# A change to a kernel

A Trainium2 kernel in raw Bass for eight cores. Each change is traced through the code before it is run; then its result is given, and at the end why.

## The inputs

From the reference program:

~~~python
kernel_name = 'mk_macaron_d2_jaxref_r4_1ac6cd'
~~~

The reference program's inputs, by name, type and shape, before any split over the cores:

~~~text
L0_attn_x: float32 [2, 2048, 256]
L0_attn_norm1_w: float32 [256]
L0_attn_norm2_w: float32 [256]
L0_attn_in_proj_w: float32 [1280, 256]
L0_attn_out_proj_w: float32 [256, 256]
L0_attn_fc_w: float32 [1024, 256]
L0_attn_proj_w: float32 [256, 1024]
L0_ffn_gamma: float32 [256]
L0_ffn_beta: float32 [256]
L0_ffn_w_q: float32 [2048, 256]
L0_ffn_keys: float32 [8, 64, 2, 128]
L0_ffn_key_in: float32 [4096, 256]
L0_ffn_key_out: float32 [4096, 256]
L1_attn_wq: float32 [16, 256, 16]
L1_attn_bq: float32 [16, 1, 16]
L1_attn_wk: float32 [16, 256, 16]
L1_attn_bk: float32 [16, 1, 16]
L1_attn_wv: float32 [16, 256, 16]
L1_attn_bv: float32 [16, 1, 16]
L1_attn_wo: float32 [256, 256]
L1_attn_bo: float32 [256]
L1_ffn_gate_W: float32 [256, 8]
L1_ffn_gate_b: float32 [8]
L1_ffn_expert_W: float32 [8, 256, 256]
L1_ffn_expert_b: float32 [8, 256]
~~~

## The kernel

This version passes the check below. Parts that the changes do not touch are left out, as marked.

~~~python
from contextlib import ExitStack
import numpy as np
import concourse.bass as bass
from concourse import mybir
F32 = mybir.dt.float32
F16 = mybir.dt.float16
BF16 = mybir.dt.bfloat16
U32 = mybir.dt.uint32
U16 = mybir.dt.uint16
ALU = mybir.AluOpType
ACT = mybir.ActivationFunctionType
AX_X = mybir.AxisListType.X
P = 128
D = 256
DH = D // P
LN_EPS = 1e-5
def wait_count(eng, sem, count):
    if count > 0:
        eng.wait_ge(sem, count)
# ... lines 20 to 53 left out
def row_statistics(c, st, NT, mean, rstd, var_eps=None, x=None, x_in=None):
    Q = NT // 4
    w = [c.sb(f"rows_w{i}", [P, NT]) for i in range(4)]
# ... lines 57 to 61 left out
    def statistics(dve):
        for t in range(NT if x_in is not None else 0):
# ... lines 64 to 67 left out
        m0, v0, m1, v1 = (st[:, 0:NT, k] for k in (1, 2, 4, 5))
# ... lines 69 to 97 left out
def peer_ffn(nc, name, x, st, ident, ident16, NALL, NT, w, yT_dram, keys_dram, x_in=None):
    gamma, beta, w_q, keysT, key_inT, key_out = w
    H, K, NK, KD = 8, 8, 64, 128
    NE = NK * NK
    NJ = NE // P
    JG = 4
    NG = NJ // JG
    HK = H * K
    S = 2 * H * NK
    HM = P // 4
    NB = 4
    MQ = P // 2 // NB
    WS = 4096.0
    KS = 64.0
# ... lines 112 to 118 stand in the diff
        keyout = c.sb("keyout", [P, 2, NJ * D], F16)
# ... lines 120 to 126 stand in the diff
            sp.dma_start(yTp[:, u % RT].rearrange("p q h n -> p (q h n)"), yT_dram[u, :, :]).then_inc(y_in[u % RT], 16)
        keys_there, keys_kept = c.sem("keys_there"), c.sem("keys_kept")
        PIECES = NALL // 2
        PIECE = NJ * D // PIECES
        assert DH * NE == NJ * D
        def piece_of(buf, part, i):
            return buf[:, part, i * PIECE:(i + 1) * PIECE]
        KEYS = tuple((buf, which, part) for which, buf in enumerate((keyin, keyout)) for part in range(2))
        with Chip(nc, name + "a") as a:
# ... lines 136 to 139 left out
            RY = 4
# ... lines 141 to 166 left out
            KEPT = NT // 2
# ... lines 168 to 185 left out
            with nc.Block() as block:
                @block.sync
                def _(sp):
                    load_rows(sp)
                    loads(sp)
                    for i in range(PAIRS):
# ... lines 192 to 197 left out
                        if i == LEAD // 2 + RY - 1:
                            for u in range(LEAD):
# ... lines 200 to 222 left out
                def _(dve):
                    statistics(dve)
                    def y_pair(i, k):
                        wait_count(dve, transposed, i - RY + 1)
                        for a in range(2):
                            t = 2 * i + a
                            ins = dve.tensor_scalar(y[:, i % RY, a, :], tile_of(x, t), mean[:, one(t)], rstd[:, one(t)],
                                                    ALU.subtract, ALU.mult)
                        ins.then_inc(y_ready, 1)
                    def stats_pair(i, k):
                        dve.wait_ge(yT_ready, i + 1)
                        for h in range(DH):
                            st = bst[:, h, i, :]
                            ins = dve.bn_stats(st, yT[:, i % RY, h, :, :].rearrange("p a n -> p (a n)"))
                        ins.then_inc(stats_done, 1)
# ... lines 238 to 307 left out
                def _(act):
                    root(act)
                    def yT_pair(i, k):
# ... lines 311 to 314 left out
                        if i < KEPT:
                            act.activation(yTh[:, i % RY, 0].rearrange("p h a n -> p (h a n)"), psT[:, i % RY, :], ACT.Copy)
                        act.activation(yT[:, i % RY].rearrange("p h a n -> p (h a n)"), psT[:, i % RY, :], ACT.Copy
                                       ).then_inc(yT_ready, 1)
                        if SPLIT_KEYS:
                            act.wait_ge(keys_in[i % RAW], 16 * (i // RAW + 1))
                            act.activation(piece_of(keyin, 0, i), raw[:, i % RAW, :], ACT.Copy, scale=KS
# ... lines 322 to 324 left out
                    for n, pairs in enumerate(FOLDS):
                        pairs_of(act, FOLDS[n - 1] if n else 2, pairs, yT_pair)
                        act.wait_ge(folded, n + 1)
                        act.activation(wc[:, n // 2, (n % 2) * 512:(n % 2 + 1) * 512], psW[:, n % 2, :],
                                       ACT.Copy).then_inc(fold_copied, 1)
# ... lines 330 to 333 left out
                    for h in range(DH):
                        act.activation(wcp[:, 0, h, :], wc[:, h, :], ACT.Identity, scale=xscale[:, h:h + 1]
                                       ).then_inc(scaled_high, 1)
                    for n in range(2):
                        act.wait_ge(shift_done, n + 1)
                        act.activation(shift_high[:, n * 512:(n + 1) * 512], psW[:, n, :], ACT.Copy, scale=KS)
                        act.activation(shift_wide[:, n * 512:(n + 1) * 512], psW[:, n, :], ACT.Copy, scale=KS
                                       ).then_inc(shift_copied, 1)
        with Chip(nc, name + "b") as b:
# ... lines 343 to 359 left out
            NC = 4
            RUN = 4
            cat = b.sb("cat", [P, NC, 2, HK], F16)
            catT = b.sb("catT", [P, 2, NC, P // 2, RUN], F16)
            iota8 = b.sb("iota8", [P, K, 2 * HK], U16)
            iota128 = b.sb("iota128", [P, P], F16)
            spot = b.sb("spot", [P, HM, NJ], F16)
            left = b.sb("left", [P, 2, HM, P], F16)
            right = b.sb("right", [P, 2, 2, HM, NJ], F16)
            A = b.sb("A", [P, 2, NJ, P])
# ... lines 370 to 374 left out
            psA = b.ps("psA", [P, 2, 512])
# ... lines 376 to 378 left out
            sims_done, sim_copied, sim_used = (
                b.sem(n) for n in ("sims_done", "sim_copied", "sim_used"))
            expo_ready, ex_ready, cat_ready, cat_turned, catT_ready = (
                b.sem(n) for n in ("expo_ready", "ex_ready", "cat_ready", "cat_turned", "catT_ready"))
            factors_ready, built, A_ready = b.sem("factors_ready"), b.sem("built"), b.sem("A_ready")
            o_done, gelu_done, prod_ready, prod_used, x_added = (
                b.sem(n) for n in ("o_done", "gelu_done", "prod_ready", "prod_used", "x_added"))
            high_ready, rest_ready, parts_ready = b.sem("high_ready"), b.sem("rest_ready"), b.sem("parts_ready")
            vec_parts_ready = b.sem("vec_parts_ready")
            neg_ready, topf_ready = b.sem("neg_ready"), b.sem("topf_ready")
# ... lines 389 to 396 stand in the diff
                return range(first, first + SPLITS.get((t, g), 0) if SPLIT_KEYS else first)
            def run(eng, step):
                for t in range(-LEAD, NT):
                    step(t, t // 2)
            def has(t):
# ... lines 402 to 408 stand in the diff
                    eng.wait_ge(vec_parts_ready, len(VEC_LOWS) * t + VEC_LOWS.index(g) + 1)
                else:
                    eng.wait_ge(parts_ready, len(LOWS) * t + LOWS.index(g) + 1)
            def before(t, g, back):
                return divmod(NG * t + g - back, NG)
            with nc.Block() as block:
                @block.gpsimd
                def _(pool):
# ... lines 417 to 419 left out
                    def step(t, i, k=None):
                        for g in range(NG):
# ... lines 422 to 427 left out
                def _(sp):
                    def load_out_keys(i):
                        wait_count(sp, out_low, i - RING + 1)
                        src = key_out.rearrange("(c j) d -> c (j d)", j=NJ)
                        sp.dma_start(G[:, i % RING, :], src[:, i * PIECE:(i + 1) * PIECE]).then_inc(out_in[i % RING], 16)
                    def step(t, i, k=None):
                        k = t % 2 if k is None else k
                        u = t + LEAD
                        if has(u) and u >= LEAD:
                            wait_count(sp, o_done, NG * (u - RT + 1))
                            load_y(sp, u)
                        if SPLIT_KEYS and t == -LEAD:
# ... lines 440 to 450 left out
                def _(pe):
                    PASSES = ((0, 0), (0, 1), (1, 0))
                    def experts(t, g, k, i):
                        if g == 0:
                            pe.wait_ge(y_in[t % RT], 16 * (t // RT + 1))
# ... lines 456 to 459 left out
                        for j in range(JG):
                            for h in range(DH):
                                at = h * NE + (g * JG + j) * P
                                for n, (kp, yp) in enumerate(PASSES):
                                    mm = pe.matmul(bank(t, g)[:, j * P:(j + 1) * P], keyin[:, kp, at:at + P],
                                                   yTp[:, t % RT, yp, h, :], start=(j == 0 and h == 0 and n == 0),
                                                   stop=(g in VEC_LOWS and n == 2), skip_group_check=True)
                        mm.then_inc(o_done, 1)
                    def subtract(t, g):
                        if t == 0 and g == 0:
                            pe.wait_ge(neg_ready, 1)
                        pe.wait_ge(high_ready, NG * t + g + 1)
                        pe.matmul(bank(t, g), neg_ident[:], GP[:, g % RING, 0, :], start=False, stop=True,
                                  skip_group_check=True).then_inc(rest_ready, 1)
                    def combine(t, g, k):
# ... lines 475 to 479 left out
                        for j in range(JG):
                            jj = g * JG + j
                            for n, (gp, kp) in enumerate(PASSES):
                                mm = pe.matmul(psX[:, k, 0:D], GP[:, g % RING, gp, j * P:(j + 1) * P],
                                               keyout[:, kp, jj * D:(jj + 1) * D],
                                               start=(jj == 0 and n == 0), stop=(jj == NJ - 1 and n == 2))
                        mm.then_inc(prod_used, 1)
                    def build(u, q):
                        h = q // (NB // 2)
                        pe.wait_ge(factors_ready, 2 * u + h + 1)
                        wait_count(pe, A_ready, NB * u + q)
                        for n in range(MQ):
                            m = (q * MQ + n) % HM
                            for part in range(2):
                                for s in range(2):
                                    rows = slice(64 * s, 64 * s + 64)
                                    mm = pe.matmul(psA[:, s, n * NJ:(n + 1) * NJ], left[rows, h, m, :],
                                                   right[rows, h, part, m, :], start=(part == 0), stop=(part == 1))
                        mm.then_inc(built, 1)
# ... lines 499 to 505 stand in the diff
                                pe.matmul(psS[:], yTp[:, u % RT, yp, h, :], wcp[:, wp, h, cols],
                                          start=(h == 0 and n == 0), stop=False)
                        pe.matmul(psS[:], shift_rows[:], shift[:, cols], start=False, stop=True).then_inc(sims_done, 1)
# ... lines 509 to 515 stand in the diff
                        mm.then_inc(cat_turned, 1)
                    def step(t, i, k=None):
                        k = t % 2 if k is None else k
# ... lines 519 to 536 stand in the diff
                        combine(NT - 1, g, 1)
                @block.scalar
                def _(act):
                    def split_high(t, g):
                        for i in splits(t, g):
                            act.wait_ge(out_in[i % RING], 16 * (i // RING + 1))
                            act.activation(piece_of(keyout, 0, i), G[:, i % RING, :], ACT.Copy, scale=KS)
                            act.activation(G[:, i % RING, :], G[:, i % RING, :], ACT.Copy, scale=KS).then_inc(out_high, 1)
                    def high(t, g):
                        act.wait_ge(prod_ready, NG * t + g + 1)
                        wait_count(act, prod_used, NG * t + g - RING + 1)
                        act.activation(GP[:, g % RING, 0, :], bank(t, g), ACT.Copy).then_inc(high_ready, 1)
# ... lines 549 to 554 stand in the diff
                        for g in range(NG):
                            split_high(t, g)
                            if has(before(t, g, 2)[0]) and before(t, g, 2)[1] in LOWS:
                                low(*before(t, g, 2))
                            if t == 0 and g == 0 and SPLIT_KEYS:
                                act.wait_ge(out_low, PIECES)
                            if has(t):
                                act.wait_ge(o_done, NG * t + g + 1)
                                wait_count(act, prod_ready, NG * t + g - RING + 1)
                                act.activation(G[:, g % RING, :], bank(t, g), ACT.Gelu, scale=1 / KS
# ... lines 565 to 597 stand in the diff
                    run(act, step)
                    high(NT - 1, NG - 1)
                    low(NT - 1, NG - 2)
                    low(NT - 1, NG - 1)
                @block.vector
                def _(dve):
                    flat = lambda ap: ap.rearrange("p h k -> p (h k)")
                    def product(t, g, k):
                        dve.wait_ge(gelu_done, NG * t + g + 1)
                        if g == 0:
                            dve.wait_ge(A_ready, NB * t + NB)
                        dve.tensor_tensor(bank(t, g), G[:, g % RING, :],
                                          A[:, k, g * JG:(g + 1) * JG, :].rearrange("p j n -> p (j n)"),
                                          ALU.mult).then_inc(prod_ready, 1)
                    def factors(u, h, stage, k):
                        ms = slice(h * HM, (h + 1) * HM)
                        def cells(ap):
                            return ap.rearrange("p m (c r) -> p m c r", r=RUN)
                        def count(width):
                            return (iota128[:, 0:width].rearrange("p (c r) -> p c r", r=RUN).unsqueeze(1)
                                    .broadcast_to([P, HM, width // RUN, RUN]))
                        def row(n, width):
                            return catT[:, k, n, ms, :].unsqueeze(2).broadcast_to([P, HM, width // RUN, RUN])
                        if stage == 0:
                            dve.wait_ge(catT_ready, u + 1)
                            wait_count(dve, built, NB * (u - 1) + (NB // 2) * (h + 1))
                            dve.tensor_tensor(cells(left[:, h]), count(P), row(0, P), ALU.is_equal)
                        elif stage == 1:
                            dve.tensor_tensor(cells(spot[:]), count(NJ), row(1, NJ), ALU.is_equal)
                        elif stage == 2:
                            dve.drain()
                            dve.tensor_tensor(cells(right[:, h, 1]), cells(spot[:]), row(3, NJ), ALU.mult)
# ... lines 630 to 671 stand in the diff
                            dve.drain()
                            dve.tensor_tensor(ixy[:].rearrange("p a n -> p (a n)"), hot[:, 0], hot[:, 1], ALU.add)
                            dve.drain()
                            dve.tensor_scalar(upper[:], ixy[:, 1, :], float(NJ), None, ALU.is_ge)
                        else:
                            twice = lambda ap: ap.unsqueeze(1).broadcast_to([P, 2, HK])
                            dve.wait_ge(ex_ready, u + 1)
# ... lines 679 to 682 left out
                            dve.scalar_tensor_tensor(out=cat[:, 0, :, :], in0=twice(ixy[:, 1, :]), scalar=float(NJ),
                                                     in1=twice(ixy[:, 0, :]), op0=ALU.is_ge, op1=ALU.add)
                            dve.scalar_tensor_tensor(out=cat[:, 1, :, :], in0=twice(upper[:]), scalar=-float(NJ),
                                                     in1=twice(ixy[:, 1, :]), op0=ALU.mult, op1=ALU.add)
                            dve.drain()
                            weighted = lambda out: dve.scalar_tensor_tensor(
                                out=out, in0=ex[:], scalar=WS, in1=inv[:].unsqueeze(1).broadcast_to([P, K, H]),
# ... lines 690 to 696 left out
                    def low(t, g):
                        dve.wait_ge(high_ready, NG * t + g + 1)
                        dve.tensor_tensor(GP[:, g % RING, 1, :], bank(t, g), GP[:, g % RING, 0, :], ALU.subtract
                                          ).then_inc(vec_parts_ready, 1)
                    def add_x(t, k):
                        dve.wait_ge(prod_used, NG * t + NG)
                        xt = tile_of(x, t)
                        dve.scalar_tensor_tensor(out=xt, in0=psX[:, k, 0:D], scalar=0.5 / (PS * KS), in1=xt,
                                                 op0=ALU.mult, op1=ALU.add).then_inc(x_added, 1)
                    def row_stats(t):
                        dve.bn_stats(st[:, t, :], x[:, t, :])
                    def step(t, i, k=None):
                        k = t % 2 if k is None else k
# ... lines 710 to 733 stand in the diff
                    add_x(NT - 1, 1)
                    dve.drain()
                    row_stats(NT - 1)
def moe_ffn(nc, name, x, st, ident, NT, w, tokens=None, x_stored=None, own=None):
    gate_w, gate_b, expert_w, expert_b = w
    E, KTOP = 8, 2
    SCORE_EPS, W_MIN = 1e-4, 0.1
    KS = 512.0
    PASSES = ((0, 0), (0, 1), (1, 0))
    GT = 4
    NGR = NT // GT
    DUOS = 2 * E // 2
    with Chip(nc, name) as c:
        mean, rstd = c.sb("mean", [P, NT]), c.sb("rstd", [P, NT])
# ... lines 748 to 786 left out
        def has(n):
            return 0 <= n < NGR
# ... lines 789 to 807 left out
        _, statistics, root = row_statistics(c, st, NT, mean, rstd)
        with nc.Block() as block:
# ... lines 810 to 894 left out
            def _(act):
                root(act)
                def copy_tiles(n, half, k):
                    act.wait_ge(turned, turns_before(n) + half + 1)
                    tiles = slice(2 * half, 2 * half + 2)
                    act.activation(yT[:, k, tiles, :, :].rearrange("p a h n -> p (a h n)"), psT[:], ACT.Copy)
                    act.activation(yTp[:, k, 0, tiles, :, :].rearrange("p a h n -> p (a h n)"), psT[:], ACT.Copy
                                   ).then_inc(turn_copied, 1)
                def copy_comb(n):
                    act.wait_ge(turned, turns_of_comb(n) + 1)
                    wait_count(act, bias_done, 2 * n)
                    act.activation(combT[:].rearrange("e a n -> e (a n)"), psT[0:E, :], ACT.Copy
                                   ).then_inc(turn_copied, 1)
                def step(n, k):
# ... lines 909 to 911 left out
                    if n == -1:
                        for h, half in WPIECES:
                            act.wait_ge(ew_in[2 * half + h], 16)
                            act.activation(ewp[:, 0, h, cols_of(half)], ew[:, h, cols_of(half)], ACT.Copy, scale=KS
# ... lines 916 to 923 left out
            def _(dve):
                statistics(dve)
                def normalise(n):
                    wait_count(dve, turned, turns_before(n - 1) + 2 if n > 0 else 0)
                    for a in range(GT):
                        t = GT * n + a
                        ins = dve.tensor_scalar(y[:, a, :], tile_of(x, t), mean[:, one(t)], rstd[:, one(t)],
                                                ALU.subtract, ALU.mult)
                    ins.then_inc(y_ready, 1)
# ... lines 933 to 943 left out
                def route_weights(n, k, piece):
# ... lines 945 to 952 left out
                    elif piece == 1:
# ... lines 954 to 974 left out
                def combine(n, u, k):
                    ep, tp = u % (E // 2), u // (E // 2)
                    for q in range(2):
# ... lines 978 to 981 left out
                        for a in range(2):
                            ta = 2 * tp + a
                            xt = tile_of(x, GT * n + ta)
                            ins = dve.scalar_tensor_tensor(out=xt, in0=psY[:, u % 2, a, q * D:(q + 1) * D],
                                                           scalar=comb[:, k, ta, e:e + 1], in1=xt,
                                                           op0=ALU.mult, op1=ALU.add)
                    ins.then_inc(duo_used, 1)
# ... lines 989 to 995 left out
                def step(n, k):
# ... lines 997 to 1005 left out
                    for u in range(DUOS):
# ... lines 1007 to 1010 left out
                        if u == 2 and has(n - 1):
                            row_stats(n - 1)
# ... lines 1013 to 1044 left out
                def row_stats(n):
                    for t in range(GT * n, GT * (n + 1) if tokens is None else GT * n):
                        dve.bn_stats(st[:, t, :], x[:, t, :])
                run(dve, step)
                row_stats(NGR - 1)
                own_part(NGR - 1)
def recurrent_block(nc, name, x, st, ident, NT, SEQ, w):
    norm1, norm2, in_projT, out_projT, fcT, projT = w
    HD = 16
# ... lines 1054 to 1056 left out
    NS = NT // GT
# ... lines 1058 to 1060 left out
    KS = 512.0
# ... lines 1062 to 1064 left out
    with Chip(nc, name) as c:
        mean, rstd, var_eps = c.sb("mean", [P, NT]), c.sb("rstd", [P, NT]), c.sb("var_eps", [P, NT])
# ... lines 1067 to 1088 left out
        FIVE = (five, odd[:].rearrange("p (f h n) -> p f h n", f=PARTS, h=DH))
# ... lines 1090 to 1099 left out
        PR = 3
# ... lines 1101 to 1146 left out
        with nc.Block() as block:
# ... lines 1148 to 1271 left out
            def _(act):
# ... lines 1273 to 1276 left out
                def copy_turned(dst, parts, base, half):
                    cols = slice(2 * half * P, 2 * (half + 1) * P)
                    src = psT[:].rearrange("p (h n) -> p h n", h=DH)
                    act.wait_ge(turned, base + half + 1)
                    act.activation(dst[:, :, cols], src, ACT.Copy)
                    act.activation(parts[:, 0, :, cols], src, ACT.Copy).then_inc(turn_copied, 1)
                def mean_square(n):
# ... lines 1284 to 1289 left out
                    act.activation(root2[:], ms[:], ACT.Sqrt, bias=r_eps[:], scale=1.0 / D).then_inc(root2_ready, 1)
                def hid_parts_high(n, m):
                    act.wait_ge(emptied, fc_base(n) + m + 1)
                    act.activation(hidp[:, 0, m, :], hid[:, m, :], ACT.Copy).then_inc(hid_high, 1)
# ... lines 1294 to 1298 left out
                def in_weights_high(hh):
                    act.wait_ge(w_scaled, hh + 1)
                    act.activation(wip[:, 0, hh, :], wi[:, hh, :], ACT.Copy, scale=KS).then_inc(w_high, 1)
                def step(n, k):
# ... lines 1303 to 1306 left out
                    if runs(n + 1):
                        wait_count(act, mixed_ready, n)
                        for m in range(TILES_P):
                            act.wait_ge(filled, proj_base(n) + m + 1)
                            dst = FIVE[1 - k][:, m // DH, m % DH, :]
                            src = psR[:, (proj_base(n) + m) % PR, :]
                            part = "qkvag"[m // DH]
                            if part in "qv":
                                ins = act.activation(dst, src, ACT.Copy, scale=1 / KS)
                            elif part == "k":
                                ins = act.activation(dst, src, ACT.Tanh, scale=1 / KS)
                            elif part == "a":
                                ins = act.activation(dst, src, ACT.Sigmoid, bias=two_bias[:], scale=1 / KS)
                            else:
                                ins = act.activation(dst, src, ACT.Sigmoid, scale=1 / KS)
                            ins.then_inc(emptied, 1)
# ... lines 1323 to 1333 left out
                    if runs(n - 1):
# ... lines 1335 to 1339 left out
                        for m in range(MF):
                            act.wait_ge(filled, fc_base(n) + m + 1)
                            act.activation(hid[:, m, :], psR[:, (fc_base(n) + m) % PR, :], ACT.Silu, scale=1 / KS).then_inc(emptied, 1)
# ... lines 1343 to 1345 left out
                    if n == -1:
                        act.wait_ge(w_scaled, DH + 1)
                        for w, parts in REST:
                            act.activation(parts[:, 0, :, :], w, ACT.Copy, scale=KS).then_inc(w_high, 1)
                run(act, step)
            @block.vector
            def _(dve):
# ... lines 1353 to 1382 left out
                def normalise(n):
                    wait_count(dve, turned, turns_h1(n - 3) + 2 if n > 0 else 0)
                    for b in range(GT):
                        t = GT * n + b
                        ins = dve.tensor_scalar(y[:, b, :], tile_of(x, t), mean[:, one(t)], scale1[:, one(t)],
                                                ALU.subtract, ALU.mult)
                    ins.then_inc(y_ready, 1)
                def second_norm(n):
# ... lines 1391 to 1395 left out
                    for b in range(GT):
                        ins = dve.tensor_scalar(h2[:, b, :], x1[:, b, :], r2[:, b:b + 1], None, ALU.mult)
                    ins.then_inc(h2_ready, 1)
# ... lines 1399 to 1501 left out
                def row_stats(n):
                    if runs(n):
                        for t in range(GT * n, GT * (n + 1)):
                            dve.bn_stats(st[:, t, :], x[:, t, :])
# ... lines 1506 to 1508 left out
def attention(nc, name, x, st, ident, identb, NB, NOWN, w, q_dram, k_dram, max_dram):
    wqk, bqk, wv, bv, woT, bo = w
    NH, HD = 16, 16
    NT = NB + NOWN
# ... lines 1513 to 1520 left out
    SCALE = float(1.0 / np.sqrt(HD))
# ... lines 1522 to 1525 left out
    NG = NT // GT
    NGK = NB // GT
    HEADS_M = P // HD
    assert NB == KB * ST and SQ == 512 and GT * P == 512
    with Chip(nc, name) as c:
        vaug = c.sb("vaug", [P, NH, NB, HD + 1])
        att = c.sb("att", [P, NH, ST, HD])
        with Chip(nc, name + "a") as a:
# ... lines 1534 to 1556 left out
            with nc.Block() as block:
# ... lines 1558 to 1561 left out
                def _(sp):
                    loads(sp)
                    for g in range(NG):
                        sp.wait_ge(split_ready, g + 1)
                        dst, at = (k_dram, g * 512) if g < NGK else (q_dram, 0)
# ... lines 1567 to 1571 left out
                    for k in range(2):
                        sp.wait_ge(stored[k], 16 * 3 * DH * len(range(k, NG, 2)))
                @block.vector
                def _(dve):
                    statistics(dve)
                    def normalise(g):
                        wait_count(dve, turned, 2 * (g - 1))
                        for q in range(GT):
                            t = g * GT + q
                            ins = dve.tensor_scalar(y[:, g % 2, q, :], x[:, t, :], mean[:, one(t)], rstd[:, one(t)],
                                                    ALU.subtract, ALU.mult)
                        ins.then_inc(y_ready, 1)
                    def values(g):
                        wide = lambda ap: ap.rearrange("p (n e) -> p n e", n=NH)
                        dve.wait_ge(v_done, g + 1)
                        for t in range(GT):
                            ins = dve.tensor_tensor(vaug[:, :, GT * g + t, 0:HD],
                                                    wide(psV[:, t // 2, (t % 2) * D:(t % 2 + 1) * D]),
                                                    wide(bv_sb[:]), ALU.add)
                        ins.then_inc(v_copied, 1)
# ... lines 1592 to 1662 left out
        LEAD = 2
        RQ = LEAD + 3
        RP = 4
        with Chip(nc, name + "b") as u_:
# ... lines 1667 to 1678 left out
            SLOTS = 4
            psA = u_.ps("psA", [P, SLOTS, 512])
# ... lines 1681 to 1688 left out
            LAG = 2
# ... lines 1690 to 1700 left out
            with nc.Block() as block:
# ... lines 1702 to 1713 left out
                def _(sp):
                    def load_rows(v):
                        wait_count(sp, keys_done, NB * (v - RQ + 1))
# ... lines 1717 to 1733 left out
                def _(pe):
# ... lines 1735 to 1752 left out
                    def values(n, t):
# ... lines 1754 to 1756 left out
                        pe.wait_ge(exp_ready, NB * n + KB * (t + 1))
# ... lines 1758 to 1762 left out
                    def turn_max(v):
                        pe.wait_ge(m_ready, v + 1)
                        slot = free_slot(("max", v))
                        pe.transpose(psA[:, slot, 0:P // 2].bitcast(BF16), mcat[:], identb[:]).then_inc(m_turned, 1)
# ... lines 1767 to 1790 left out
                def _(act):
                    for n in steps:
                        for t in range(ST):
                            if runs(n):
                                wait_count(act, pv_done, ST * n + t - RP + 1)
                                for kb in range(KB):
                                    at = NB * n + KB * t + kb
                                    act.wait_ge(keys_done, at + 1)
                                    act.activation(pt[:, (ST * n + t) % RP, kb, :], psE[:, at % 3, :], ACT.Exp,
                                                   scale=SCALE).then_inc(exp_ready, 1)
                            if t == 1 and runs(n - 1):
                                act.wait_ge(pv_done, ST * n)
                                wait_count(act, o_turned, n - 1)
                                act.activation(oS[:], psO[:], ACT.Copy).then_inc(o_copied, 1)
                @block.vector
                def _(dve):
# ... lines 1807 to 1821 left out
                    for n in steps:
                        for t in range(ST):
# ... lines 1824 to 1826 left out
                            for kb in range(KB):
                                if runs(n + LEAD):
                                    i = use_of["scores", n + LEAD, t, kb]
                                    dve.wait_ge(scores_done, KB * (ST * (n + LEAD) + t) + kb + 1)
# ... lines 1831 to 1919 left out
SEQ = 2048
# ... lines 1921 to 1924 left out
def build(nc, a, out, q_dram, k_dram, max_dram, yT_dram, keys_dram):
    tokens = out.rearrange("(t p) d -> p t d", p=P)
    x_in = a["x"].rearrange("(t p) d -> p t d", p=P)
    NALL, NB, NOWN = x_in.shape[1], SEQ // P, tokens.shape[1]
    peer = tuple(a[n] for n in ("gamma", "beta", "w_q", "keysT", "key_inT", "key_out"))
    mix = tuple(a[n] for n in ("norm1", "norm2", "in_projT", "out_projT", "fcT", "projT"))
    moe = tuple(a[n] for n in ("gate_W", "gate_b", "expert_W", "expert_b"))
    att = tuple(a[n] for n in ("wqk", "bqk", "wv", "bv", "woT", "bo"))
    with Chip(nc, "all") as c:
        x, st = c.sb("x", [P, NALL, D]), c.sb("st", [P, NALL, 6])
        ident, ident16, identb = c.sb("ident", [P, P]), c.sb("ident16", [P, P], F16), c.sb("identb", [P, P], BF16)
        out_stored = c.sem("out_stored")
        make_identities(nc, ident, ident16, identb)
        peer_ffn(nc, "peer0", x, st, ident, ident16, NALL, NALL, peer, yT_dram, keys_dram, x_in)
        recurrent_block(nc, "mix", x, st, ident, NALL, SEQ, mix)
        peer_ffn(nc, "peer1", x, st, ident, ident16, NALL, NB, peer, yT_dram, keys_dram)
        with Chip(nc, "own") as o:
            moe_ffn(nc, "moe0", x, st, ident, NB, moe, own=OwnTokens(o, a["whose"], NB))
        attention(nc, "att", x, st, ident, identb, NB, NOWN, att, q_dram, k_dram, max_dram)
        own = slice(NB, NB + NOWN)
        moe_ffn(nc, "moe1", x[:, own, :], st[:, own, :], ident, NOWN, moe, tokens, out_stored)
def kernel(L0_attn_x, L0_attn_norm1_w, L0_attn_norm2_w, L0_attn_in_proj_w, L0_attn_out_proj_w, L0_attn_fc_w,
# ... lines 1947 to 1964 left out
    B, S, _ = L0_attn_x.shape
# ... lines 1966 to 1968 left out
    for core in range(CORES):
# ... lines 1970 to 1978 left out
    q_dram = nc.dram_tensor("q_scratch", (16, 3, D // 16, own), BF16, kind="Internal").ap()
    k_dram = nc.dram_tensor("k_scratch", (16, 3, D // 16, S), BF16, kind="Internal").ap()
    max_dram = nc.dram_tensor("max_scratch", (3 * own // P, P), BF16, kind="Internal").ap()
    keys_dram = nc.dram_tensor("keys_scratch", (2, 2, P, L0_ffn_key_in.size // P), F16, kind="Internal").ap()
    yT_dram = nc.dram_tensor("yT_scratch", (B * S // P, P, 2 * D), F16, kind="Internal").ap()
# ... lines 1984 to 1986 left out
~~~

## The check

Each version is built for the chip and then run in the instruction-level simulator with its race detector on. The run must end, and the outputs must be finite and agree with the reference within bounds. A version can fail by a data race, a semaphore race, a deadlock, NaN or inf, wrong values, a read of memory that it has not written, or a refusal by the build. The simulator fills memory that was never written with NaN and refuses most reads of bytes that still belong to an earlier tile.

## Change 1, to the kernel above

~~~diff
--- before.py
+++ after.py
@@ -112,7 +112,7 @@
     PS = 16.0
     RING = 4
     LAG = 3
-    LEAD = 4
+    LEAD = 3
     with Chip(nc, name) as c:
         SPLIT_KEYS = x_in is not None
         keyin = c.sb("keyin", [P, 2, DH * NE], F16)
@@ -120,7 +120,7 @@
         wcp = c.sb("wcp", [P, 2, DH, S], F16)
         shift = c.sb("shift", [P, S], F16)
         shift_rows = c.sb("shift_rows", [P, P], F16)
-        RT = LEAD + 1
+        RT = LEAD + 2
         yTp = c.sb("yTp", [P, RT, 2, DH, P], F16)
         y_in = [c.sem(f"y_in{k}") for k in range(RT)]
         def load_y(sp, u):
@@ -389,8 +389,7 @@
             consts = b.sem("consts")
             out_in = [b.sem(f"out_in{k}") for k in range(RING)]
             out_high, out_low = b.sem("out_high"), b.sem("out_low")
-            SPLITS = {(-LEAD, NG - 1): 4, (1 - LEAD, 0): 2, (1 - LEAD, 1): 2, (1 - LEAD, 2): 2,
-                      (2 - LEAD, 0): 3, (2 - LEAD, 1): 3}
+            SPLITS = {(-LEAD, NG - 1): 9, (1 - LEAD, 4): 3, (2 - LEAD, 1): 2, (2 - LEAD, 2): 2}
             assert sum(SPLITS.values()) == PIECES and JG * P == PIECE
             def splits(t, g):
                 first = sum(n for at, n in SPLITS.items() if at < (t, g))
@@ -402,7 +401,7 @@
                 return 0 <= t < NT
             def bank(t, g):
                 return psO[:, (NG * t + g) % BANKS, :]
-            VEC_LOWS = (1, 2, 4, 5)
+            VEC_LOWS = (0, 2, 3, 5)
             LOWS = tuple(g for g in range(NG) if g not in VEC_LOWS)
             def wait_parts(eng, t, g):
                 if g in VEC_LOWS:
@@ -499,7 +498,7 @@
                     def similarities(u, s):
                         pe.wait_ge(y_in[u % RT], 16 * (u // RT + 1))
                         wait_count(pe, sim_copied, 2 * u + s)
-                        wait_count(pe, catT_ready, u - LEAD + 3)
+                        wait_count(pe, catT_ready, u - LEAD + 2)
                         cols = slice(s * 512, (s + 1) * 512)
                         for h in range(DH):
                             for n, (wp, yp) in enumerate(PASSES):
@@ -509,7 +508,7 @@
                     def turn(u):
                         pe.wait_ge(cat_ready, u + 1)
                         wait_count(pe, catT_ready, u)
-                        wait_count(pe, sim_copied, 2 * min(u - 2 + LEAD, NT))
+                        wait_count(pe, sim_copied, 2 * min(u - 1 + LEAD, NT))
                         for n in range(NC):
                             mm = pe.transpose(psI[:, n * P:(n + 1) * P], cat[:, n, :, :].rearrange("p s n -> p (s n)"),
                                               ident16[:])
@@ -519,18 +518,20 @@
                         for g in range(NG):
                             if has(t):
                                 experts(t, g, k, i)
-                            if g == 1 and has(t + 2):
+                            if g == 7 and has(t + 2):
                                 turn(t + 2)
-                            if g % 2 == 1 and has(t + 1):
-                                build(t + 1, g // 2)
+                            if g in (4, 5, 7) and has(t + 1):
+                                build(t + 1, (4, 5, 7).index(g))
                             if g >= LAG and has(t):
                                 combine(t, g - LAG, k)
                             if g < LAG and has(t - 1):
                                 combine(t - 1, NG - LAG + g, 1 - k)
-                            if g in (3, 5) and has(t + LEAD):
-                                similarities(t + LEAD, g // 5)
+                            if g in (2, 4) and has(t + LEAD):
+                                similarities(t + LEAD, g // 4)
                             if has(before(t, g, 1)[0]) and before(t, g, 1)[1] in LOWS:
                                 subtract(*before(t, g, 1))
+                            if g == 7 and has(t + 1):
+                                build(t + 1, 3)
                     run(pe, step)
                     subtract(NT - 1, NG - 1)
                     for g in range(NG - LAG, NG):
@@ -549,6 +550,12 @@
                     def low(t, g):
                         act.wait_ge(rest_ready, len(LOWS) * t + LOWS.index(g) + 1)
                         act.activation(GP[:, g % RING, 1, :], bank(t, g), ACT.Copy).then_inc(parts_ready, 1)
+                    def copy_built(u, q, k):
+                        act.wait_ge(built, NB * u + q + 1)
+                        wait_count(act, prod_ready, NG * (u - 1))
+                        dst = A[:, k, :, :].rearrange("p j (s m) -> p s j m", s=2)[:, :, :, q * MQ:(q + 1) * MQ]
+                        src = psA[:].rearrange("p s (m j) -> p s j m", j=NJ)
+                        act.activation(dst, src, ACT.Copy, scale=PS / WS).then_inc(A_ready, 1)
                     def step(t, i, k=None):
                         k = t % 2 if k is None else k
                         u = t + LEAD
@@ -565,33 +572,30 @@
                                                ).then_inc(gelu_done, 1)
                             if has(before(t, g, 1)[0]):
                                 high(*before(t, g, 1))
-                            if g == 2 and has(t + 2):
-                                v = t + 2
+                            if g == 0 and has(t + 1):
+                                v = t + 1
                                 act.wait_ge(cat_turned, v + 1)
                                 wait_count(act, factors_ready, 2 * v - 2)
                                 for s in range(2):
                                     src = psI[64 * s:64 * s + 64, 0:NC * P].rearrange("p (n s m) -> p n s m", n=NC, s=2)
-                                    ins = act.activation(catT[64 * s:64 * s + 64, k, :, :, :],
+                                    ins = act.activation(catT[64 * s:64 * s + 64, 1 - k, :, :, :],
                                                          src[:, :, s, :].unsqueeze(3).broadcast_to([64, NC, P // 2, RUN]),
                                                          ACT.Copy)
                                 ins.then_inc(catT_ready, 1)
-                            if g == 3 and has(t + 3):
-                                act.wait_ge(sim_used, t + 4)
+                            if g == 1 and has(t + 2):
+                                act.wait_ge(sim_used, t + 3)
                                 turned = topf[:].rearrange("p k r -> p r k")
                                 act.activation(turned[:, 0:H, :], topi[:, 0:H, :], ACT.Copy, scale=2.0)
                                 act.activation(turned[:, H:2 * H, :], topi[:, H:2 * H, :], ACT.Copy).then_inc(topf_ready, 1)
-                            if g % 2 == 1 and has(t + 1):
-                                q = g // 2
-                                act.wait_ge(built, NB * (t + 1) + q + 1)
-                                wait_count(act, prod_ready, NG * t)
-                                dst = A[:, 1 - k, :, :].rearrange("p j (s m) -> p s j m", s=2)[:, :, :, q * MQ:(q + 1) * MQ]
-                                src = psA[:].rearrange("p s (m j) -> p s j m", j=NJ)
-                                act.activation(dst, src, ACT.Copy, scale=PS / WS).then_inc(A_ready, 1)
-                            if g == 6 and has(t + 3):
-                                act.wait_ge(expo_ready, t + 4)
+                            if g in (4, 5, 7) and has(t + 1):
+                                copy_built(t + 1, (4, 5, 7).index(g), 1 - k)
+                            if g == 7 and has(t + 1):
+                                copy_built(t + 1, 3, 1 - k)
+                            if g == 2 and has(t + 2):
+                                act.wait_ge(expo_ready, t + 3)
                                 act.activation(ex[:], expo[:], ACT.Exp, scale=1 / KS).then_inc(ex_ready, 1)
-                            if g in (4, 7) and has(u):
-                                half = g // 7
+                            if g in (3, 5) and has(u):
+                                half = g // 5
                                 act.wait_ge(sims_done, 2 * u + half + 1)
                                 wait_count(act, sim_used, u)
                                 act.activation(sim[:, half * 512:(half + 1) * 512], psS[:], ACT.Copy).then_inc(sim_copied, 1)
@@ -630,42 +634,43 @@
                         else:
                             dve.tensor_tensor(cells(right[:, h, 0]), cells(spot[:]), row(2, NJ), ALU.mult
                                               ).then_inc(factors_ready, 1)
-                    def picks(u, g):
-                        if g == 0:
+                    def picks(u, stage):
+                        if stage == 0:
                             for r in range(2 * H):
                                 if r % H == 0:
                                     dve.wait_ge(sim_copied, 2 * u + r // H + 1)
                                 dve.max(top[:, r, :], sim[:, r * NK:(r + 1) * NK])
-                        elif g == 1:
+                        elif stage == 1:
                             dve.drain()
                             for r in range(2 * H):
                                 ins = dve.max_index(topi[:, r, :], top[:, r, :], sim[:, r * NK:(r + 1) * NK])
                             ins.then_inc(sim_used, 1)
+                        elif stage == 2:
+                            dve.drain()
                             dve.tensor_tensor(pair, top[:, 0:H, :].unsqueeze(3).broadcast_to([P, H, K, K]),
                                               top[:, H:2 * H, :].unsqueeze(2).broadcast_to([P, H, K, K]), ALU.add)
-                        elif g == 2:
                             dve.drain()
                             for r in range(H):
                                 dve.max(best[:, :, r], pair[:, r, :, :].rearrange("p a b -> p (a b)"))
-                        elif g == 3:
                             dve.drain()
                             dve.tensor_tensor(expo[:], best[:], best[:, 0:1, :].broadcast_to([P, K, H]),
                                               ALU.subtract).then_inc(expo_ready, 1)
+                        elif stage == 3:
                             for r in range(H):
                                 dve.max_index(pick[:, :, r], best[:, :, r], pair[:, r, :, :].rearrange("p a b -> p (a b)"))
-                        elif g == 4:
+                        elif stage == 4:
                             dve.drain()
                             dve.tensor_scalar(rank[:, 0, :], flat(pick[:]), 3, None, ALU.logical_shift_right)
                             dve.tensor_scalar(rank[:, 1, :], flat(pick[:]), K - 1, None, ALU.bitwise_and)
                             dve.drain()
                             dve.tensor_tensor(hot, rank[:].rearrange("p a n -> p (a n)").unsqueeze(1).broadcast_to([P, K, 2 * HK]),
                                               iota8[:], ALU.is_equal)
-                        elif g == 5:
+                        elif stage == 5:
                             dve.wait_ge(topf_ready, u + 1)
                             hv = hot.rearrange("p k (a r h) -> p (k a) r h", a=2, h=H)
                             of = topf[:].rearrange("p k (a h) -> p (k a) h", a=2).unsqueeze(2).broadcast_to([P, 2 * K, K, H])
                             dve.tensor_tensor(hv, hv, of, ALU.mult)
-                        elif g == 6:
+                        elif stage == 6:
                             for width in (K // 2, K // 4):
                                 dve.drain()
                                 dve.tensor_tensor(hot[:, 0:width], hot[:, 0:width], hot[:, width:2 * width], ALU.add)
@@ -710,24 +715,24 @@
                         for g in range(NG):
                             if g == LAG + 1 and has(t - 1):
                                 add_x(t - 1, 1 - k)
-                            if g == 3 and has(t + 1):
-                                factors(t + 1, 1, 3, 1 - k)
-                            if g == 7 and has(t + 2):
-                                factors(t + 2, 0, 3, k)
                             if has(t):
                                 product(t, g, k)
                                 if g - 1 in VEC_LOWS:
                                     low(t, g - 1)
-                            if g < 3 and has(t + 1):
-                                factors(t + 1, 1, g, 1 - k)
-                            if 4 <= g < 7 and has(t + 2):
-                                factors(t + 2, 0, g - 4, k)
+                            if g == 0 and has(t + 2):
+                                picks(t + 2, 2)
+                            if g < 6 and has(t + 1):
+                                factors(t + 1, g // 3, g % 3, 1 - k)
+                                if g % 3 == 2:
+                                    factors(t + 1, g // 3, 3, 1 - k)
                             if g == LAG + 2 and (has(t - 1) or has(t + 3)):
                                 dve.drain()
                                 if has(t - 1):
                                     row_stats(t - 1)
-                            if has(t + 3):
-                                picks(t + 3, g)
+                            if 0 < g < 6 and has(t + 2):
+                                picks(t + 2, g + 2)
+                            if g >= 6 and has(t + 3):
+                                picks(t + 3, g - 6)
                     dve.tensor_scalar(neg_ident[:], ident16[:], -1.0, None, ALU.mult).then_inc(neg_ready, 1)
                     dve.wait_ge(consts, 1)
                     run(dve, step)
~~~

### Trace

1. Hunks in order.
- LEAD 4→3 and RT = LEAD+2. This touches yTp and y_in.
- SPLITS is rewritten (G ring, keyout, out_high, out_low).
- VEC_LOWS becomes (0,2,3,5), so LOWS is (1,4,6,7).
- PE `similarities` waits for catT_ready u-LEAD+2. `turn` waits for sim_copied 2·min(u-1+LEAD, NT).
- PE step: turn(t+2) at g=7; builds at g=4,5,7 and q=3 late in g=7; similarities at g=2,4.
- ACT: copy_built helper; catT copy for t+1 at g=0; topf for t+2 at g=1; ex at g=2; sim copies at g=3,5.
- DVE `picks` stages are regrouped: pair, best and expo all fall in stage 2, and the pick indices are stage 3.
- DVE step: stage 2 at g=0, stages 3..7 at g=1..5 for t+2, stages 0 and 1 at g=6,7 for t+3; factors for t+1 at g=0..5.

2. RT stays 5 (3+2), so yTp does not grow. SP at step t loads u=t+3 after o_done ≥ 8·(t-1). The slot's old user is tile t-2, whose last o_done is 8(t-1). Covered.

3. Phase "a" loads the first tiles at `i == LEAD // 2 + RY - 1`, now i=4 instead of 5. Tile 2 belongs to pair 1. Is its store to yT_dram known complete? The store and its waits are in left-out lines, so nothing is concluded.

4. SPLITS: 9+3+2+2 = 16, equal to the old 4+6+6 that satisfied the assert. The ranges are 0..8, 9..11, 12..13 and 14..15, consecutive in (t,g) order. Nine pieces through a ring of 4: `load_out_keys` waits for out_low i-3, and low comes from the other engine's split. ACT only needs out_in, so piece 4 waits for piece 0's low part, which follows piece 0's high. No cycle. The last piece is at (-1,2), before `act.wait_ge(out_low, PIECES)` at (0,0).

5. Low parts: DVE calls low(t,g-1) for g-1 in 0,2,3,5, all inside g=1..6. ACT calls low for 1,4,6,7 two groups later, with 6 and 7 of the last tile in the tail. PE subtracts 1,4,6 one group later, and 7 at the next g=0 or in the tail. `stop` on n==2 follows VEC_LOWS. Counts use len 4 and index as before. PE combine(t,4) at g=7 needs ACT low(t,4) at g=6, which needs subtract(t,4) from PE g=5. It closes.

6. Possible cycles, taking a middle step t.
- ACT (t,0) waits for cat_turned t+2, from turn(t+1) at PE (t-1,7). That needs cat_ready from DVE stage 7 at (t-1,5).
- Similarities(t+3) at PE (t,2) wait for catT_ready t+2, given by ACT (t,0).
- turn(t+2) at (t,7) waits for sim_copied 2(t+4), from ACT (t,5).
- The sim copy for t+3 waits for sim_used t+3, from DVE stage 1 of tile t+2 at (t-1,7).
- DVE stage 0 of t+3 at (t,6) needs both copies, which are done at ACT g=5.
- build(t+1,0) at g=4 needs factors_ready 2(t+1)+1, from DVE (t,2). q=2 at g=7 needs DVE (t,5).
- build q=3 needs A_ready of q=2, which ACT gives in g=7 after its high(t,6).
- product(t+1,0) needs A_ready 4(t+1)+4, from ACT (t,7).
For the first trip, t=-3: similarities(0), wait count -1, is skipped. For the last, turn(31) at t=29 uses min(33,32)=32, and tile 31's copies come at t=28. No cycle is found.

7. catT: ACT writes slot 1-k for v=t+1, and factors(t+1,…,1-k) read that slot. Reuse waits for factors_ready 2v-2, meaning tile v-2 is finished. Left and right halves are guarded by built 4(u-1)+2(h+1). Good.

8. topi, topf, ex: topi of t+2 is read by ACT at (t,1). DVE rewrites it at (t,7), after stage 5 waited for topf_ready t+3. ACT rewrites topf only after sim_used of the next tile, past the old stage 5 and a drain. expo and ex are ordered through expo_ready, which follows stage 7 of the preceding tile with drains between. Stage 2 drains before pair, before best and before expo, so stage 3 reads drained data.

9. DVE same-engine dependences between stages 4 and 5. Stage 4 ends with `dve.tensor_tensor(hot, ..., iota8[:], ALU.is_equal)`. Stage 5 has only `dve.wait_ge(topf_ready, u + 1)` and then `tensor_tensor(hv, hv, of, ALU.mult)`, where hv is a view of hot. Is there a drain between? Before the change stage 5 ran at g=5, directly after
`if g == LAG + 2 and (has(t - 1) or has(t + 3)): dve.drain()`, and has(t+3) was exactly the condition of picks. That drain is still at g=5, but stage 5 is now called at g=3 by `picks(t + 2, g + 2)`.

10. By hand at t=-2, u=0. At g=2, has(-2) and has(-1) are false, so there is no product and no factors; picks(0,4) writes hot. At g=3 there is again neither, and picks(0,5) follows at once. Only the topf_ready ≥ 1 wait lies between. ACT raises it after sim_used ≥ 1, from stage 1 at (-3,7), so it says nothing about the hot write. In a middle step product(t,3), low(t,2) and factors(t+1,1,0) intervene. Their waits are gelu_done, high_ready, catT_ready and built, none of them raised by or after the stage 4 instruction of this tile. Low(t,2)'s high_ready follows prod_ready of product(t,2), issued before stage 4. factors stage 0 has no drain.

11. Does queue order close it? The Trainium skill's Vector page says the automatic pipeline flush does not make a same-engine read-after-write safe; a wait on the producer or one intervening operation was measured to help. At t=-2 there is neither. The kernel itself drains before other printed reads of this kind, for instance stage 6 before each hot add.

12. The rest of DVE. Stage 6 drains first. factors stage 1 writes spot at g=1 or 4, stage 2 drains before reading, and stage 3 follows that drain. add_x at g=4 then the drain at g=5 then row_stats stay covered. Stage 7's opening is partly left out.

13. Weighing: counts, slots and waits across engines close. One dependence has lost its drain, hot from stage 4 to stage 5, met for the first tile of the first peer block on every schedule. The forecast is an unordered write and read of hot on the vector engine, reported as a data race.

Verdict before the run: it fails with a data race (chance of passing: 6 in 100).

### Result

The version failed with a data race.

~~~text
RaceCondition: Single-core race (core 0)
READ(peer0b_pairs) without proper synchronization with prior op WRITE(peer0b_pairs) which is DVE instruction #195, but this READ is only synchronized with DVE instructions through #194.
Prior Instruction I-22960 : DVE TensorTensor out=[dt.float16@peer0b_pairs_set:[[1024, 128], [1, 1024]]] in=[dt.uint16@peer0b_rank_set:[[128, 128], [0, 8], [1, 128]], dt.uint16@peer0b_iota8_set:[[1024, 128], [1, 1024]]] op=AluOpType.is_equal 
Current Instruction I-22962 : DVE TensorTensor wait:S[peer0b_topf_ready]>=1 out=[dt.float16@peer0b_pairs_set:[[1024, 128], [1, 1024]]] in=[dt.float16@peer0b_pairs_set:[[1024, 128], [1, 1024]], dt.float16@peer0b_topf_set:[[128, 128], [8, 16], [0, 8], [1, 8]]] op=AluOpType.mult 
~~~

## Trying a fix

Steps 9 to 11 found it: I-22960, DVE instruction #195, is stage 4's `is_equal` write of hot in peer0b_pairs; I-22962 is stage 5's multiply, synchronised only through #194. Stage 5 needs its own drain, holding at every step, rather than a drain tied to g.

~~~diff
--- before.py
+++ after.py
@@ -667,4 +667,5 @@
                                               iota8[:], ALU.is_equal)
                         elif stage == 5:
+                            dve.drain()
                             dve.wait_ge(topf_ready, u + 1)
                             hv = hot.rearrange("p k (a r h) -> p (k a) r h", a=2, h=H)
~~~

The drain stands after stage 4's write of hot and before stage 5's read, for every tile and in both peer blocks. It changes no count or buffer and adds no wait on another engine, so no cycle can come of it. In the other regrouped stages the reads of what earlier stages wrote follow a drain, for stage 3 those in stage 2. What remains is a second fault in left-out lines: the first loads of yTp, the key pieces' schedule, or the opening of stage 7. Chance of passing: 83 in 100.

The patched version passed the check.

The run confirms that a drain inside stage 5 orders the pair in the simulator, and no second fault was named; the patched version was not run on a chip. The patch cures the fault. It gives up any overlap of stage 4's last write with stage 5, also in middle steps, and no part of change 1. The forecast's remaining doubts were about left-out lines. The drain at g=5 stays, though without has(t - 1) no `row_stats` follows it.

## Why change 1 failed

The rule comes from the message and the Trainium skill's Vector engine page: queue order and the automatic flush do not make a read after a write on the same engine safe. In the kernel before change 1, stage 5 ran at g=5, after the drain under `g == LAG + 2 and (has(t - 1) or has(t + 3))`, with at most `row_stats(t - 1)` between. Moving the picks left that drain behind.

On a chip the order is not guaranteed either: that page reports stale data on trn2 when the next operation reads just the tail of a tile that was just written. Here the read starts at the head of `hot`, and this kernel was not run on a chip, so whether it would read stale data is open.

The trace in hindsight. Steps 9 and 10 decided it, and both hold: the pair of stages, the drain left at g=5, and t=-2 with nothing between. Step 3 left the phase "a" stores open, and step 4's low split and step 12's stage 7 opening rest on left-out lines. The patched version passes with LEAD, SPLITS, VEC_LOWS and the moved builds unchanged, which settles for the simulator the doubts in steps 3, 4 and 12.

To carry over. When pipeline stages on the vector engine are moved to other loop positions, list each drain that stood in the loop body rather than in the stage, and check that every write and later read of one buffer still has a drain or a wait raised after the write, especially in the prologue, where other work is absent.
